# A change to a kernel

A Trainium2 kernel in raw Bass. Each change is traced through the code before it is run; then its result is given, and at the end why.

## The inputs

From the reference program:

~~~python
kernel_name = 'mk_dlrm_tower_d1_rec_r8_303dd6'
~~~

The reference program's inputs, by name, type and shape:

~~~text
dense_ctx: float32 [1024, 16]
ids: int32 [1024, 32]
tbl_0: float32 [12500, 64]
tbl_1: float32 [125000, 64]
tbl_2: float32 [1000, 64]
tbl_3: float32 [12500, 64]
tbl_4: float32 [12500, 64]
tbl_5: float32 [125000, 64]
tbl_6: float32 [12500, 64]
tbl_7: float32 [125000, 64]
tbl_8: float32 [1000, 64]
tbl_9: float32 [1000, 64]
tbl_10: float32 [1000, 64]
tbl_11: float32 [1000, 64]
tbl_12: float32 [1250, 64]
tbl_13: float32 [1000, 64]
tbl_14: float32 [1250, 64]
tbl_15: float32 [12500, 64]
tbl_16: float32 [1250, 64]
tbl_17: float32 [1000, 64]
tbl_18: float32 [12500, 64]
tbl_19: float32 [1250, 64]
tbl_20: float32 [12500, 64]
tbl_21: float32 [12500, 64]
tbl_22: float32 [1250, 64]
tbl_23: float32 [1000, 64]
tbl_24: float32 [1250, 64]
tbl_25: float32 [1250, 64]
tbl_26: float32 [1000, 64]
tbl_27: float32 [1000, 64]
tbl_28: float32 [1000, 64]
tbl_29: float32 [1000, 64]
tbl_30: float32 [1000, 64]
tbl_31: float32 [1000, 64]
W_top1: float32 [512, 512]
b_top1: float32 [512]
W_top2: float32 [512, 256]
b_top2: float32 [256]
W_top3: float32 [256, 1]
L0_rec_kernel: float32 [64, 496, 64]
~~~

## The kernel

This version passes the check below.

~~~python
from contextlib import ExitStack
import numpy as np
import concourse.bass as bass
from concourse import mybir
F32 = mybir.dt.float32
I32 = mybir.dt.int32
ALU = mybir.AluOpType
ACT = mybir.ActivationFunctionType
AX_X = mybir.AxisListType.X
P = 128
FIELDS = 32
EMBED = 64
BATCH = 1024
DENSE = 16
HID1, HID2 = 512, 256
TILES = BATCH // P
PAIRS = FIELDS * (FIELDS - 1) // 2
HALVES = 2
SLOTS = 8
BANK = SLOTS * EMBED
GROUPS = 4
GROUP = FIELDS // GROUPS
GROUP_PAIRS = GROUP // 2
def full(m, c):
    return [(m, SLOTS * c, SLOTS, 0)]
def ragged(*pieces):
    block, at = [], 0
    for m in pieces:
        first = m // GROUP_PAIRS * GROUP
        block.append((m, first, 2 * m - first, at))
        at += 2 * m - first
    assert at == SLOTS
    return block
DIAGONAL = [(2 * s + half, s, half) for half in range(HALVES) for s in range(SLOTS)]
def plan_blocks():
    def fulls(m):
        return [full(m, c) for c in range(m // GROUP_PAIRS)]
    blocks = [
        ragged(1, 3), *fulls(4), *fulls(5), ragged(2, 6), *fulls(6), *fulls(7), ragged(5, 7),
        *fulls(8), *fulls(9), *fulls(10), *fulls(11), ragged(9, 11),
        *fulls(12), *fulls(13), *fulls(14)[:1], ragged(10, 14), *fulls(14)[1:],
        *fulls(15)[:1], ragged(13, 15), DIAGONAL, *fulls(15)[1:]]
    order = "STTSTTS" "STTSSTTSS" "STTSSTTSSTTSSTT"
    plan = list(zip(blocks, [kind == "T" for kind in order], strict=True))
    assert all(len(b) == 1 and b[0][2] == SLOTS for b, turned in plan if turned)
    return plan
PLAN = plan_blocks()
BLOCKS = [b for b, _ in PLAN]
TURNED = [t for _, t in PLAN]
NB = len(BLOCKS)
NT = sum(TURNED)
NS = NB - NT
T_INDEX = [sum(TURNED[:n]) for n in range(NB)]
S_INDEX = [n - T_INDEX[n] for n in range(NB)]
TURNED_AT = [n for n in range(NB) if TURNED[n]]
FIRST_PARTS = [(0, 4), (4, 6), (6, 8), (8, 10), (10, 12), (12, 14), (14, 16)]
PARTS = [(0, 8), (8, 12), (12, 16)]
def part_of(parts, n):
    return next(p for p, (_, stop) in enumerate(parts) if max(piece[0] for piece in BLOCKS[n]) < stop)
LOW = SLOTS // 2
ON_DVE = 4
USLOTS = 3
SRING = 5
TRING = 13
EMBS = 2
GATHER_AT = [
    ("u", 6), ("u", 7), ("u", 9), ("mlp", 0), ("u", 10), ("u", 11), ("u", 13), ("mlp", 2), ("u", 14), ("u", 15),
    ("u", 17), ("u", 18), ("mlp", 3), ("u", 19), ("u", 20), ("u", 22), ("u", 23), ("pick", 1), ("u", 24), ("u", 25),
    ("pick", 4), ("pick", 7), ("u", 27), ("u", 29), ("u", 30), ("pick", 10)]
OWN_GATHER_AT = [
    ("u", 0), ("u", 2), ("u", 3), ("u", 4), ("pick", 12), ("pick", 15)]
FIRST_GATHERS = {16: ("turn", 0, 1), 18: ("u", 0, 2), 20: ("turn", 0, 2), 23: ("u", 0, 4), 24: ("u", 0, 5),
                 27: ("u", 0, 6), 29: ("turn", 0, 3), 31: ("u", 0, 7)}
assert len(GATHER_AT) + len(OWN_GATHER_AT) == FIELDS
OWED = 5
def gather_step(t, f):
    early = f < len(GATHER_AT)
    tile, step = (t - 1, GATHER_AT[f]) if early else (t, OWN_GATHER_AT[f - len(GATHER_AT)])
    if tile == 0 and step[0] == "mlp":
        step = ("u", MLP_STEPS_AT[step[1]])
    return tile, step
def gather_at(t, f):
    tile, (kind, at) = gather_step(t, f)
    if kind == "pick":
        at = PICKS_AT[at // PORTION]
    if kind == "mlp":
        at = MLP_STEPS_AT[at]
    return tile * NB + at
def gathers_due(at):
    return sum(gather_at(t, f) <= at for t in range(1, TILES) for f in range(FIELDS))
def places(n):
    if BLOCKS[n] is DIAGONAL:
        return [(half * SLOTS + s, 2 * m, 2 * m + 1) for m, s, half in DIAGONAL]
    return [(half * SLOTS + at + d, i0 + d, 2 * m + half)
            for half in range(HALVES) for m, i0, w, at in BLOCKS[n] for d in range(w)]
def act_slots(n):
    return [s for s, _, _ in places(n) if s < HALVES * SLOTS - ON_DVE]
ACT_COLUMN = [sum(len(act_slots(k)) for k in range(n) if not TURNED[k]) for n in range(NB)]
ON_ACT = sum(len(act_slots(n)) for n in range(NB) if not TURNED[n])
STRAIGHT = ON_ACT + NS * ON_DVE
S_CHUNKS = (STRAIGHT + DENSE) // P
T_CHUNKS = NT * HALVES * SLOTS // P
CHUNKS = S_CHUNKS + T_CHUNKS
QUAD = 32
PICK = T_CHUNKS * P
assert (STRAIGHT + DENSE) % P == 0 and (NT * HALVES * SLOTS) % P == 0 and CHUNKS == 4
def sum_place(b, half, d):
    return d % T_CHUNKS, QUAD * (half * HALVES + d // T_CHUNKS), b
def pair_row(i, j):
    return i * (2 * FIELDS - i - 1) // 2 + j - i - 1
def w1_rows():
    rows = [None] * (T_CHUNKS * P)
    for n in range(NB):
        if TURNED[n]:
            (m, i0, _, _), = BLOCKS[n]
            for half in range(HALVES):
                for d in range(SLOTS):
                    chunk, quad, place = sum_place(T_INDEX[n], half, d // 2)
                    rows[chunk * P + quad + 2 * place + d % 2] = pair_row(i0 + d, 2 * m + half)
    straight = [n for n in range(NB) if not TURNED[n]]
    rows += [pair_row(i, j) for n in straight for s, i, j in places(n) if s in act_slots(n)]
    rows += [pair_row(i, j) for n in straight for s, i, j in places(n) if s not in act_slots(n)]
    return rows + list(range(PAIRS, PAIRS + DENSE))
K_PER_LOAD = 2
K_WITH_PART = [4, 6, 8, 10, 12, 14, 16]
FIRST_TURN_AT = {0: 0, 1: 1, 3: 2, 7: 3, 11: 4, 16: 5, 21: 6}
EARLY_TURN_AT = 26
TURN_AT = {5: 1, 13: 2}
def slot_uses():
    uses = []
    for t in range(TILES):
        for n in range(NB):
            if t == 0 and n in FIRST_TURN_AT:
                uses.append(("turn", 0, FIRST_TURN_AT[n]))
            uses.append(("u", t, n))
            if t > 0 and n in TURN_AT:
                uses.append(("turn", t, TURN_AT[n]))
            if t + 1 < TILES and n == EARLY_TURN_AT:
                uses.append(("turn", t + 1, 0))
    return uses
SLOT_USE = {use: at for at, use in enumerate(slot_uses())}
def used(t, n):
    return SLOT_USE["u", t, n] + 1
def turned(t, n):
    return SLOT_USE["turn", t, part_of(PARTS if t else FIRST_PARTS, n)] + 1
assert all(turned(t, n) < used(t, n) for t in range(TILES) for n in range(NB))
PORTION = NT // 4
LATE_SPREAD_AT, HIDDEN1_AT, LATE_HIDDEN1_AT, HIDDEN2_AT, SUMS_AT, LATE_SUMS_AT, SPREAD_AT = 5, 9, 13, 18, 23, 26, 30
LAST_SPREAD_AT = 28
PICKS_AT = [SUMS_AT, LATE_SUMS_AT, SPREAD_AT, LATE_SPREAD_AT]
MLP_STEPS_AT = [HIDDEN1_AT, HIDDEN1_AT, LATE_HIDDEN1_AT, HIDDEN2_AT]
STEPS = 3
LOGIT = CHUNKS - 1
def build(nc, ids, tables, k_pairs, dense, w1, b1, w2, b2, w3, ident, pick, out):
    with ExitStack() as ctx:
        def sb(name, shape, dt=F32):
            return ctx.enter_context(nc.sbuf_tensor(name, shape, dt))
        def sem(name):
            return ctx.enter_context(nc.semaphore(name))
        k_sb = sb("k_sb", [P, NB * BANK])
        emb = [sb(f"emb{u}", [P, FIELDS * EMBED]) for u in range(EMBS)]
        emb_t = [sb(f"emb_t{u}", [P, FIELDS // 2, P]) for u in range(2)]
        prod_s = [sb(f"prod_s{s}", [P, HALVES * BANK]) for s in range(SRING)]
        prod_t = [sb(f"prod_t{s}", [P, HALVES * BANK]) for s in range(TRING)]
        h0 = [sb(f"h0_{t}", [P, STRAIGHT + DENSE]) for t in range(TILES)]
        h0_t = sb("h0_t", [P, CHUNKS, P])
        h1_t = sb("h1_t", [P, 4, P])
        h2_t = sb("h2_t", [P, 2, P])
        y_row = sb("y_row", [1, BATCH])
        w1_sb = sb("w1_sb", [P, 4, HID1])
        w2_sb = sb("w2_sb", [P, 4, HID2])
        w3_sb = sb("w3_sb", [P, 2])
        b1_sb = sb("b1_sb", [P, 4])
        b2_sb = sb("b2_sb", [P, 2])
        id_sb = sb("id_sb", [P, P])
        pick_sb = sb("pick_sb", [P, 62])
        ids_sb = sb("ids_sb", [P, TILES, FIELDS], I32)
        u_ps = [ctx.enter_context(nc.psum_tensor(f"u_ps{s}", [P, HALVES * BANK], F32)) for s in range(USLOTS)]
        side_ps = ctx.enter_context(nc.psum_tensor("side_ps", [P, 4, P], F32))
        acc_ps = ctx.enter_context(nc.psum_tensor("acc_ps", [P, 2, 2 * P], F32))
        first_ids_loaded = sem("first_ids_loaded")
        ids_loaded = sem("ids_loaded")
        id_loaded = sem("id_loaded")
        pick_loaded = sem("pick_loaded")
        weights_loaded = sem("weights_loaded")
        dense_loaded = sem("dense_loaded")
        first_gathered = [sem(f"first_gathered{p}") for p in range(len(FIRST_PARTS))]
        gathered = [[sem(f"gathered{b}_{p}") for p in range(len(PARTS))] for b in range(EMBS)]
        k_loaded = [sem(f"k_loaded{c}") for c in range(K_WITH_PART[-1])]
        issued = sem("issued")
        slot_filled = sem("slot_filled")
        slot_emptied = sem("slot_emptied")
        summed_v = sem("summed_v")
        summed_a = sem("summed_a")
        acc_copied = sem("acc_copied")
        picked = sem("picked")
        mlp_mm = sem("mlp_mm")
        mlp_step = sem("mlp_step")
        logit_mm = sem("logit_mm")
        side_copied = sem("side_copied")
        last_turned = sem("last_turned")
        last_copied = sem("last_copied")
        last_h1_mm = sem("last_h1_mm")
        last_h1_a = sem("last_h1_a")
        last_h1_v = sem("last_h1_v")
        last_h2_mm = sem("last_h2_mm")
        last_h2_a = sem("last_h2_a")
        last_h2_v = sem("last_h2_v")
        y_copied = sem("y_copied")
        stored = sem("stored")
        last = TILES - 1
        h1_ps = [u_ps[SLOT_USE["u", last, n] % USLOTS][:, half * BANK:half * BANK + P]
                 for n in (NB - 3, NB - 2) for half in range(2)]
        h2_ps = [u_ps[SLOT_USE["u", last, NB - 1] % USLOTS][:, half * BANK:half * BANK + P] for half in range(2)]
        spread_ps = acc_ps[:, (last + 1) % 2].rearrange("p (c b) -> p c b", c=S_CHUNKS)
        block = ctx.enter_context(nc.Block())
        @block.gpsimd
        def _(pool):
            pool.wait_ge(first_ids_loaded, 16)
            for t in range(TILES):
                if t == 1:
                    pool.wait_ge(ids_loaded, 16)
                for f in range(FIELDS):
                    parts = PARTS if t else FIRST_PARTS
                    part = next(p for p, (_, stop) in enumerate(parts) if f < 2 * stop)
                    arrived = gathered[t % EMBS][part] if t else first_gathered[part]
                    if t > 0:
                        tile, (kind, at) = gather_step(t, f)
                        if kind == "u":
                            pool.wait_ge(slot_filled, used(tile, at))
                        elif kind == "pick":
                            of = tile - 1 if at >= 3 * PORTION else tile
                            pool.wait_ge(picked, of * NT + at + 1)
                        else:
                            pool.wait_ge(mlp_step, (tile - 1) * len(MLP_STEPS_AT) + at + 1)
                    elif f in FIRST_GATHERS:
                        pool.wait_ge(slot_emptied, SLOT_USE[FIRST_GATHERS[f]] + 1)
                    nc.gpsimd.indirect_dma_start(
                        emb[t % EMBS][:, f * EMBED:(f + 1) * EMBED], None, tables[f],
                        bass.IndirectOffsetOnAxis(ap=ids_sb[:, t, f:f + 1], axis=0),
                    ).then_inc(arrived, 16)
                    if t > 0:
                        pool.nop().then_inc(issued, 1)
        @block.sync
        def _(sp):
            by_tile = ids.rearrange("(t p) f -> p t f", p=P)
            sp.dma_start(ids_sb[:, 0], by_tile[:, 0]).then_inc(first_ids_loaded, 16)
            sp.dma_start(id_sb[:], ident).then_inc(id_loaded, 16)
            sp.dma_start(ids_sb[:, 1:], by_tile[:, 1:]).then_inc(ids_loaded, 16)
            c = 0
            for p, stop in enumerate(K_WITH_PART):
                while c < stop:
                    if c == 1 or (c > 1 and c == K_WITH_PART[p - 1]):
                        first, last = FIRST_PARTS[p]
                        sp.wait_ge(first_gathered[p], 16 * 2 * (last - first))
                    cols = slice(c * K_PER_LOAD * BANK, min((c + 1) * K_PER_LOAD, NB) * BANK)
                    sp.dma_start(k_sb[:, cols], k_pairs[:, cols]).then_inc(k_loaded[c], 16)
                    c += 1
            sp.dma_start(pick_sb[:], pick).then_inc(pick_loaded, 16)
            for t in range(TILES):
                sp.dma_start(h0[t][:, STRAIGHT:], dense[bass.ts(t, P), :]).then_inc(dense_loaded, 16)
            sp.dma_start(w1_sb[:], w1.rearrange("(c p) n -> p c n", p=P)).then_inc(weights_loaded, 16)
            sp.dma_start(w2_sb[:], w2.rearrange("(c p) n -> p c n", p=P)).then_inc(weights_loaded, 16)
            sp.dma_start(w3_sb[:], w3).then_inc(weights_loaded, 16)
            sp.dma_start(b1_sb[:], b1).then_inc(weights_loaded, 16)
            sp.dma_start(b2_sb[:], b2).then_inc(weights_loaded, 16)
            for t in range(TILES):
                sp.wait_ge(y_copied, t + 1)
                sp.dma_start(out[:, bass.ts(t, P)], y_row[:, bass.ts(t, P)]).then_inc(stored, 16)
            sp.wait_ge(stored, 16 * TILES)
        @block.scalar
        def _(act):
            def sum_block(t, n):
                act.wait_ge(slot_emptied, used(t, n))
                product = prod_s[(t * NS + S_INDEX[n]) % SRING]
                for at, s in enumerate(act_slots(n)):
                    slot = product[:, s * EMBED:(s + 1) * EMBED]
                    column = ACT_COLUMN[n] + at
                    done = nc.scalar.activation(slot, slot, ACT.Copy, accum_out=acc_ps[:, t % 2, column:column + 1])
                done.then_inc(summed_a, 1)
            def copy_acc(t):
                act.wait_ge(summed_a, (t + 1) * NS)
                nc.scalar.activation(h0[t][:, :ON_ACT], acc_ps[:, t % 2, :ON_ACT], ACT.Copy).then_inc(acc_copied, 1)
            def copy_spread(t):
                act.wait_ge(mlp_mm, 3 * t + 1)
                nc.scalar.activation(h0_t[:], side_ps[:], ACT.Copy).then_inc(side_copied, 1)
            def hidden1(t):
                act.wait_ge(mlp_mm, 3 * t + 2)
                for m in range(4):
                    done = nc.scalar.activation(h1_t[:, m], side_ps[:, m], ACT.Relu, bias=b1_sb[:, m:m + 1])
                done.then_inc(side_copied, 1)
            def hidden2(t):
                act.wait_ge(mlp_mm, 3 * t + 3)
                for m in range(2):
                    done = nc.scalar.activation(h2_t[:, m], side_ps[:, m], ACT.Relu, bias=b2_sb[:, m:m + 1])
                done.then_inc(side_copied, 1)
            def copy_logit(t):
                act.wait_ge(logit_mm, t + 1)
                if t + 1 < TILES:
                    act.wait_ge(picked, (t + 1) * NT + PORTION)
                nc.scalar.activation(y_row[:, bass.ts(t, P)], side_ps[0:1, LOGIT], ACT.Copy).then_inc(y_copied, 1)
            for t in range(TILES):
                if t == 1:
                    act.wait_ge(weights_loaded, 80)
                for n in range(NB):
                    if not TURNED[n]:
                        sum_block(t, n)
                    if t > 0 and n == 0:
                        copy_acc(t - 1)
                    if t > 0 and n == LATE_SPREAD_AT:
                        copy_spread(t - 1)
                    if t > 0 and n == LATE_HIDDEN1_AT:
                        hidden1(t - 1)
                    if t > 0 and n == HIDDEN2_AT:
                        hidden2(t - 1)
                    if t > 0 and n == SUMS_AT:
                        copy_logit(t - 1)
            copy_acc(last)
            act.wait_ge(last_turned, 1)
            nc.scalar.activation(h0_t[:, T_CHUNKS:], spread_ps, ACT.Copy).then_inc(last_copied, 1)
            act.wait_ge(picked, TILES * NT)
            nc.scalar.activation(h0_t[:, :T_CHUNKS], side_ps[:, :T_CHUNKS], ACT.Copy).then_inc(last_copied, 1)
            for m in (0, 2):
                act.wait_ge(last_h1_mm, m + 1)
                nc.scalar.activation(h1_t[:, m], h1_ps[m], ACT.Relu, bias=b1_sb[:, m:m + 1]).then_inc(last_h1_a, 1)
            act.wait_ge(last_h2_mm, 1)
            nc.scalar.activation(h2_t[:, 0], h2_ps[0], ACT.Relu, bias=b2_sb[:, 0:1]).then_inc(last_h2_a, 1)
            copy_logit(last)
        @block.vector
        def _(dve):
            def copy_turned(t, part):
                at = SLOT_USE["turn", t, part]
                dve.wait_ge(slot_filled, at + 1)
                first, last = FIRST_PARTS[part] if t == 0 else PARTS[part]
                turned_half = u_ps[at % USLOTS][:].rearrange("p (h m b) -> p m h b", h=HALVES, b=P // 2)
                nc.vector.tensor_copy(emb_t[t % 2][:, first:last, :].rearrange("p m (h b) -> p m h b", h=HALVES),
                                      turned_half[:, :last - first]).then_inc(slot_emptied, 1)
            def multiply(t, n):
                at = SLOT_USE["u", t, n]
                dve.wait_ge(slot_filled, at + 1)
                u = u_ps[at % USLOTS][:].rearrange("p (h x) -> p h x", h=HALVES)
                if TURNED[n]:
                    at = t * NT + T_INDEX[n]
                    if at >= TRING:
                        dve.wait_ge(picked, at - TRING + 1)
                    (_, i0, _, _), = BLOCKS[n]
                    low = emb_t[t % 2][:, i0 // 2:i0 // 2 + LOW, :].rearrange("p k b -> p (k b)")
                    done = nc.vector.tensor_tensor(
                        prod_t[at % TRING][:].rearrange("p (h x) -> p h x", h=HALVES), u,
                        low.unsqueeze(1).to_broadcast([P, HALVES, BANK]), ALU.mult)
                else:
                    at = t * NS + S_INDEX[n]
                    if at >= SRING:
                        dve.wait_ge(summed_a, at - SRING + 1)
                        dve.wait_ge(summed_v, at - SRING + 1)
                    product = prod_s[at % SRING][:].rearrange("p (h x) -> p h x", h=HALVES)
                    if BLOCKS[n] is DIAGONAL:
                        by_four = emb[t % EMBS][:].rearrange("p (s f e) -> p f s e", f=4, e=EMBED)
                        done = nc.vector.tensor_tensor(
                            product.rearrange("p h (s e) -> p h s e", e=EMBED),
                            u.rearrange("p h (s e) -> p h s e", e=EMBED), by_four[:, 1:3], ALU.mult)
                        done.then_inc(slot_emptied, 1)
                        return
                    for _, i0, w, s in BLOCKS[n]:
                        cols = slice(s * EMBED, (s + w) * EMBED)
                        low = emb[t % EMBS][:, i0 * EMBED:(i0 + w) * EMBED]
                        done = nc.vector.tensor_tensor(
                            product[:, :, cols], u[:, :, cols],
                            low.unsqueeze(1).to_broadcast([P, HALVES, w * EMBED]), ALU.mult)
                done.then_inc(slot_emptied, 1)
            def sum_block(t, n):
                dve.wait_ge(slot_emptied, used(t, n))
                product = prod_s[(t * NS + S_INDEX[n]) % SRING]
                cols = slice((HALVES * SLOTS - ON_DVE) * EMBED, HALVES * SLOTS * EMBED)
                column = ON_ACT + S_INDEX[n] * ON_DVE
                nc.vector.tensor_reduce(h0[t][:, column:column + ON_DVE],
                                        product[:, cols].rearrange("p (n e) -> p n e", e=EMBED), AX_X, ALU.add,
                                        ).then_inc(summed_v, 1)
            for t in range(TILES):
                for n in range(NB):
                    if t == 0 and n in FIRST_TURN_AT:
                        copy_turned(0, FIRST_TURN_AT[n])
                    multiply(t, n)
                    if t > 0 and n in TURN_AT:
                        copy_turned(t, TURN_AT[n])
                    if t + 1 < TILES and n == EARLY_TURN_AT:
                        copy_turned(t + 1, 0)
                    if n > 0 and not TURNED[n - 1]:
                        sum_block(t, n - 1)
                if not TURNED[NB - 1]:
                    sum_block(t, NB - 1)
            dve.wait_ge(weights_loaded, 80)
            for m in (1, 3):
                dve.wait_ge(last_h1_mm, m + 1)
                nc.vector.tensor_scalar(h1_t[:, m], h1_ps[m], b1_sb[:, m:m + 1], 0.0, ALU.add, ALU.max,
                                        ).then_inc(last_h1_v, 1)
            dve.wait_ge(last_h2_mm, 2)
            nc.vector.tensor_scalar(h2_t[:, 1], h2_ps[1], b2_sb[:, 1:2], 0.0, ALU.add, ALU.max).then_inc(last_h2_v, 1)
        @block.tensor
        def _(pe):
            def slot_free(at):
                if at >= USLOTS:
                    pe.wait_ge(slot_emptied, at - USLOTS + 1)
                return u_ps[at % USLOTS]
            def turn_part(t, part):
                if t == 0:
                    first, stop = FIRST_PARTS[part]
                    pe.wait_ge(first_gathered[part], 16 * 2 * (stop - first))
                else:
                    first, stop = PARTS[part]
                    fills = t // EMBS if t % EMBS == 0 else t // EMBS + 1
                    pe.wait_ge(gathered[t % EMBS][part], 16 * 2 * (stop - first) * fills)
                u = slot_free(SLOT_USE["turn", t, part])
                for m in range(first, stop):
                    for half in range(HALVES):
                        rows = slice(half * P // 2, (half + 1) * P // 2)
                        at = half * BANK + (m - first) * P // 2
                        done = nc.tensor.transpose(u[:, at:at + P // 2],
                                                   emb[t % EMBS][rows, 2 * m * EMBED:(2 * m + 2) * EMBED],
                                                   id_sb[rows, rows])
                done.then_inc(slot_filled, 1)
            def block_u(t, n):
                due = gathers_due(t * NB + n - OWED)
                if due > gathers_due(t * NB + n - OWED - 1):
                    pe.wait_ge(issued, due)
                pe.wait_ge(slot_emptied, turned(t, n))
                u = slot_free(SLOT_USE["u", t, n])
                if t == 0:
                    pe.wait_ge(k_loaded[n // K_PER_LOAD], 16)
                if BLOCKS[n] is DIAGONAL:
                    for m, s, half in sorted(DIAGONAL):
                        rows = slice(half * EMBED, (half + 1) * EMBED)
                        done = nc.tensor.matmul(
                            u[:, half * BANK + s * EMBED:half * BANK + (s + 1) * EMBED], emb_t[t % 2][rows, m],
                            k_sb[rows, n * BANK + s * EMBED:n * BANK + (s + 1) * EMBED], start=True, stop=True)
                    done.then_inc(slot_filled, 1)
                    return
                for m, _, w, s in BLOCKS[n]:
                    if TURNED[n]:
                        for d in range(LOW):
                            for half in range(HALVES):
                                rows = slice(half * EMBED, (half + 1) * EMBED)
                                done = nc.tensor.matmul(
                                    u[:, half * BANK + d * P:half * BANK + (d + 1) * P],
                                    k_sb[rows, n * BANK + d * P:n * BANK + (d + 1) * P],
                                    emb_t[t % 2][rows, m], start=True, stop=True)
                        continue
                    for half in range(HALVES):
                        rows = slice(half * EMBED, (half + 1) * EMBED)
                        done = nc.tensor.matmul(
                            u[:, half * BANK + s * EMBED:half * BANK + (s + w) * EMBED],
                            emb_t[t % 2][rows, m],
                            k_sb[rows, n * BANK + s * EMBED:n * BANK + (s + w) * EMBED], start=True, stop=True)
                done.then_inc(slot_filled, 1)
            def pick_sums(t, first, stop):
                for b in range(first, stop):
                    at = t * NT + b
                    pe.wait_ge(slot_emptied, used(t, TURNED_AT[b]))
                    for half in range(HALVES):
                        for d in range(0, LOW, T_CHUNKS):
                            _, quad, place = sum_place(b, half, d)
                            cols = slice(half * BANK + d * P, half * BANK + d * P + PICK)
                            done = nc.tensor.matmul(
                                side_ps[quad:quad + QUAD, :T_CHUNKS].rearrange("p c b -> p (c b)"),
                                pick_sb[:, 30 - 2 * place:62 - 2 * place], prod_t[at % TRING][:, cols],
                                start=(b == 0), stop=(b == NT - 1))
                    done.then_inc(picked, 1)
            def sums(t):
                if t > 0:
                    logit(t - 1)
                pick_sums(t, 0, PORTION)
            def late_sums(t):
                if t > 0:
                    pe.wait_ge(y_copied, t)
                pick_sums(t, PORTION, 2 * PORTION)
            def late_spread(t):
                pick_sums(t, 3 * PORTION, NT)
                spread_straight(t, side_ps[:, T_CHUNKS:]).then_inc(mlp_mm, 1)
            def spread_straight(t, to):
                pe.wait_ge(summed_v, (t + 1) * NS)
                pe.wait_ge(acc_copied, t + 1)
                for c in range(S_CHUNKS):
                    done = nc.tensor.transpose(to[:, c], h0[t][:, c * P:(c + 1) * P], id_sb[:])
                return done
            def hidden1(t, portion):
                if portion == 0:
                    pe.wait_ge(side_copied, STEPS * t + 1)
                for m in range(2 * portion, 2 * portion + 2):
                    for c in range(4):
                        done = nc.tensor.matmul(side_ps[:, m], w1_sb[:, c, m * P:(m + 1) * P], h0_t[:, c],
                                                start=(c == 0), stop=(c == 3))
                    if m == 3:
                        done.then_inc(mlp_mm, 1)
                    else:
                        done.then_inc(mlp_step, 1)
            def hidden2(t):
                pe.wait_ge(side_copied, STEPS * t + 2)
                for m in range(2):
                    for c in range(4):
                        done = nc.tensor.matmul(side_ps[:, m], w2_sb[:, c, m * P:(m + 1) * P], h1_t[:, c],
                                                start=(c == 0), stop=(c == 3))
                    if m == 1:
                        done.then_inc(mlp_mm, 1)
                    else:
                        done.then_inc(mlp_step, 1)
            def logit(t):
                pe.wait_ge(side_copied, STEPS * t + 3)
                logit_sums().then_inc(logit_mm, 1)
            def logit_sums():
                for c in range(2):
                    done = nc.tensor.matmul(side_ps[0:1, LOGIT], w3_sb[:, c:c + 1], h2_t[:, c],
                                            start=(c == 0), stop=(c == 1))
                return done
            def last_hidden1(c):
                pe.wait_ge(slot_emptied, used(last, NB - 2))
                for m in range(4):
                    done = nc.tensor.matmul(h1_ps[m], w1_sb[:, c, m * P:(m + 1) * P], h0_t[:, c],
                                            start=(c == T_CHUNKS), stop=(c == T_CHUNKS - 1))
                    if c == T_CHUNKS - 1:
                        done.then_inc(last_h1_mm, 1)
            def last_hidden2():
                pe.wait_ge(slot_emptied, used(last, NB - 1))
                for c in range(4):
                    if c % 2 == 0:
                        pe.wait_ge(last_h1_a, c // 2 + 1)
                    else:
                        pe.wait_ge(last_h1_v, c // 2 + 1)
                    for m in range(2):
                        done = nc.tensor.matmul(h2_ps[m], w2_sb[:, c, m * P:(m + 1) * P], h1_t[:, c],
                                                start=(c == 0), stop=(c == 3))
                        if c == 3:
                            done.then_inc(last_h2_mm, 1)
            pe.wait_ge(id_loaded, 16)
            for t in range(TILES):
                if t == 1:
                    pe.wait_ge(weights_loaded, 80)
                    pe.wait_ge(dense_loaded, 16 * TILES)
                for n in range(NB):
                    if t == 0 and n in FIRST_TURN_AT:
                        turn_part(0, FIRST_TURN_AT[n])
                    block_u(t, n)
                    if t > 0:
                        if n == LATE_SPREAD_AT:
                            late_spread(t - 1)
                        if n == HIDDEN1_AT:
                            hidden1(t - 1, 0)
                        if n == LATE_HIDDEN1_AT:
                            hidden1(t - 1, 1)
                        if n == HIDDEN2_AT:
                            hidden2(t - 1)
                        if n in TURN_AT:
                            turn_part(t, TURN_AT[n])
                    if n == SUMS_AT:
                        if t == 0:
                            pe.wait_ge(pick_loaded, 16)
                        sums(t)
                    if n == LATE_SUMS_AT:
                        late_sums(t)
                    if n == EARLY_TURN_AT and t + 1 < TILES:
                        turn_part(t + 1, 0)
                    if n == (SPREAD_AT if t + 1 < TILES else LAST_SPREAD_AT):
                        pick_sums(t, 2 * PORTION, 3 * PORTION)
            pick_sums(last, 3 * PORTION, NT - 1)
            spread_straight(last, spread_ps).then_inc(last_turned, 1)
            pick_sums(last, NT - 1, NT)
            pe.wait_ge(last_copied, 1)
            for c in range(T_CHUNKS, CHUNKS):
                last_hidden1(c)
            pe.wait_ge(last_copied, 2)
            for c in range(T_CHUNKS):
                last_hidden1(c)
            last_hidden2()
            pe.wait_ge(last_h2_a, 1)
            pe.wait_ge(last_h2_v, 1)
            logit_sums().then_inc(logit_mm, 1)
def by_partition(v):
    return np.ascontiguousarray(np.asarray(v).reshape(-1, P).T)
def k_by_block(k):
    blocks = np.empty((HALVES, EMBED, NB, SLOTS, EMBED), k.dtype)
    for n in range(NB):
        for s, i, j in places(n):
            pair = k[:, pair_row(i, j)]
            swapped = BLOCKS[n] is DIAGONAL and s < SLOTS
            blocks[s // SLOTS, :, n, s % SLOTS] = pair.T if swapped else pair
    return blocks.reshape(HALVES * EMBED, NB * BANK)
def kernel(**inputs):
    import concourse.bacc as bacc
    from concourse.bass_utils import run_bass_kernel_spmd
    pick = np.zeros((P, 62), np.float32)
    pick[:EMBED, 30] = 1
    pick[EMBED:, 31] = 1
    arrays = {
        "ids": np.asarray(inputs["ids"]),
        "k_pairs": np.ascontiguousarray(k_by_block(np.asarray(inputs["L0_rec_kernel"]))),
        "dense": np.asarray(inputs["dense_ctx"]),
        "w1": np.asarray(inputs["W_top1"])[w1_rows()],
        "b1": by_partition(inputs["b_top1"]),
        "w2": np.asarray(inputs["W_top2"]),
        "b2": by_partition(inputs["b_top2"]),
        "w3": by_partition(inputs["W_top3"]),
        "ident": np.eye(P, dtype=np.float32),
        "pick": pick,
    }
    for f in range(FIELDS):
        arrays[f"tbl_{f}"] = np.asarray(inputs[f"tbl_{f}"])
    nc = bacc.Bacc("TRN2", target_bir_lowering=False, num_devices=1)
    ap = {n: nc.dram_tensor(n, a.shape, mybir.dt.from_np(a.dtype), kind="ExternalInput").ap()
          for n, a in arrays.items()}
    out = nc.dram_tensor("out", (1, BATCH), F32, kind="ExternalOutput").ap()
    build(nc, ap["ids"], [ap[f"tbl_{f}"] for f in range(FIELDS)], ap["k_pairs"], ap["dense"],
          ap["w1"], ap["b1"], ap["w2"], ap["b2"], ap["w3"], ap["ident"], ap["pick"], out)
    r = run_bass_kernel_spmd(nc, [arrays], core_ids=[0])
    return r.results[0]["out"].reshape(BATCH, 1)
~~~

## The check

Each version is built for the chip and then run in the instruction-level simulator with its race detector on. The run must end, and the outputs must be finite and agree with the reference within bounds. A version can fail by a data race, a semaphore race, a deadlock, NaN or inf, wrong values, a read of memory that it has not written, or a refusal by the build. The simulator fills memory that was never written with NaN and refuses most reads of bytes that still belong to an earlier tile. The race detector takes semaphore waits and drains, with what follows from them, as order. Queue order serves between TensorE's matmuls and transposes, except in the row-tile case below; on another engine it does not order a compute instruction's write after an earlier compute instruction's read, whatever the distance. It also counts as data races, when nothing orders them, two engines on one PSUM bank and 32-partition quadrant, reads included; two matmuls from different row tiles of one tiling mode into one bank and quadrant; and two Pool instructions in which different Q7 cores both read or both write the same 16 partitions, the cores being counted from each operand's start partition. A wait on an engine's compute instruction covers its earlier compute instructions. Most reads of SBUF or PSUM bytes last written under another tensor's name are refused, padding included.

## Change 1, to the kernel above

~~~diff
--- before.py
+++ after.py
@@ -1,4 +1,5 @@
 from contextlib import ExitStack
+from dataclasses import dataclass
 import numpy as np
 import concourse.bass as bass
 from concourse import mybir
@@ -21,28 +22,34 @@
 GROUPS = 4
 GROUP = FIELDS // GROUPS
 GROUP_PAIRS = GROUP // 2
+@dataclass(frozen=True)
+class Work:
+    lower: tuple
+    upper: tuple
+    products: tuple
+    slots: int = SLOTS
+    def pieces(self):
+        both = [(0, *p) for p in self.lower], [(1, *p) for p in self.upper]
+        return [p for k in range(2) for side in both for p in side[k:k + 1]]
 def full(m, c):
-    return [(m, SLOTS * c, SLOTS, 0)]
-def ragged(*pieces):
-    block, at = [], 0
-    for m in pieces:
-        first = m // GROUP_PAIRS * GROUP
-        block.append((m, first, 2 * m - first, at))
-        at += 2 * m - first
-    assert at == SLOTS
-    return block
-DIAGONAL = [(2 * s + half, s, half) for half in range(HALVES) for s in range(SLOTS)]
+    return Work(((m, 0, SLOTS),), ((m, 0, SLOTS),), ((0, SLOTS, SLOTS * c, SLOTS * c),))
+def own_first(g):
+    m, f = GROUP_PAIRS * g, GROUP * g
+    return Work(((m + 1, 0, 3), (m + 2, 3, 4)), ((m + 1, 0, 2), (m + 2, 2, 5)),
+                ((0, 2, f, f), (2, 1, f + 3, f + 4), (3, 4, f, f)), 7)
+def own_last(g):
+    m, f = GROUP_PAIRS * g, GROUP * g
+    return Work(((m, 0, 1), (m + 3, 1, 6)), ((m + 3, 0, 7),), ((0, 1, f + 1, f + 6), (1, 6, f, f)), 7)
 def plan_blocks():
     def fulls(m):
         return [full(m, c) for c in range(m // GROUP_PAIRS)]
     blocks = [
-        ragged(1, 3), *fulls(4), *fulls(5), ragged(2, 6), *fulls(6), *fulls(7), ragged(5, 7),
-        *fulls(8), *fulls(9), *fulls(10), *fulls(11), ragged(9, 11),
-        *fulls(12), *fulls(13), *fulls(14)[:1], ragged(10, 14), *fulls(14)[1:],
-        *fulls(15)[:1], ragged(13, 15), DIAGONAL, *fulls(15)[1:]]
-    order = "STTSTTS" "STTSSTTSS" "STTSSTTSSTTSSTT"
+        own_first(0), own_last(0), *fulls(4), *fulls(5), *fulls(6), own_first(1), *fulls(7), own_last(1),
+        *fulls(8), *fulls(9), *fulls(10), own_first(2), *fulls(11), own_last(2),
+        *fulls(12), *fulls(13), *fulls(14), own_first(3), *fulls(15)[:2], own_last(3), *fulls(15)[2:]]
+    order = "SSSTTSSSTSSTTTST" "TSTSSSTTTSTSTTST"
     plan = list(zip(blocks, [kind == "T" for kind in order], strict=True))
-    assert all(len(b) == 1 and b[0][2] == SLOTS for b, turned in plan if turned)
+    assert all(len(b.products) == 1 for b, turned in plan if turned)
     return plan
 PLAN = plan_blocks()
 BLOCKS = [b for b, _ in PLAN]
@@ -50,13 +57,14 @@
 NB = len(BLOCKS)
 NT = sum(TURNED)
 NS = NB - NT
+K_AT = [EMBED * sum(b.slots for b in BLOCKS[:n]) for n in range(NB + 1)]
 T_INDEX = [sum(TURNED[:n]) for n in range(NB)]
 S_INDEX = [n - T_INDEX[n] for n in range(NB)]
 TURNED_AT = [n for n in range(NB) if TURNED[n]]
 FIRST_PARTS = [(0, 4), (4, 6), (6, 8), (8, 10), (10, 12), (12, 14), (14, 16)]
 PARTS = [(0, 8), (8, 12), (12, 16)]
 def part_of(parts, n):
-    return next(p for p, (_, stop) in enumerate(parts) if max(piece[0] for piece in BLOCKS[n]) < stop)
+    return next(p for p, (_, stop) in enumerate(parts) if max(piece[0] for piece in BLOCKS[n].lower) < stop)
 LOW = SLOTS // 2
 ON_DVE = 4
 USLOTS = 3
@@ -64,13 +72,14 @@
 TRING = 13
 EMBS = 2
 GATHER_AT = [
-    ("u", 6), ("u", 7), ("u", 9), ("mlp", 0), ("u", 10), ("u", 11), ("u", 13), ("mlp", 2), ("u", 14), ("u", 15),
-    ("u", 17), ("u", 18), ("mlp", 3), ("u", 19), ("u", 20), ("u", 22), ("u", 23), ("pick", 1), ("u", 24), ("u", 25),
-    ("pick", 4), ("pick", 7), ("u", 27), ("u", 29), ("u", 30), ("pick", 10)]
+    ("u", 9), ("u", 10), ("u", 12), ("mlp", 2), ("u", 13), ("u", 14), ("u", 15), ("u", 17), ("u", 18), ("mlp", 3),
+    ("u", 19), ("u", 21), ("u", 22), ("pick", 0), ("pick", 3), ("u", 24), ("u", 26), ("pick", 4), ("pick", 7),
+    ("u", 28), ("u", 29), ("u", 31), ("pick", 10)]
 OWN_GATHER_AT = [
-    ("u", 0), ("u", 2), ("u", 3), ("u", 4), ("pick", 12), ("pick", 15)]
-FIRST_GATHERS = {16: ("turn", 0, 1), 18: ("u", 0, 2), 20: ("turn", 0, 2), 23: ("u", 0, 4), 24: ("u", 0, 5),
-                 27: ("u", 0, 6), 29: ("turn", 0, 3), 31: ("u", 0, 7)}
+    ("u", 0), ("u", 1), ("u", 3), ("pick", 15), ("u", 4), ("u", 5), ("u", 6), ("u", 8), ("mlp", 0)]
+FIRST_GATHERS = {16: ("turn", 0, 1), 18: ("u", 0, 3), 20: ("turn", 0, 2), 23: ("u", 0, 5), 24: ("u", 0, 7),
+                 25: ("u", 0, 8), 26: ("u", 0, 9), 27: ("u", 0, 10), 28: ("u", 0, 11), 29: ("u", 0, 12),
+                 30: ("u", 0, 13), 31: ("u", 0, 14)}
 assert len(GATHER_AT) + len(OWN_GATHER_AT) == FIELDS
 OWED = 5
 def gather_step(t, f):
@@ -89,12 +98,15 @@
 def gathers_due(at):
     return sum(gather_at(t, f) <= at for t in range(1, TILES) for f in range(FIELDS))
 def places(n):
-    if BLOCKS[n] is DIAGONAL:
-        return [(half * SLOTS + s, 2 * m, 2 * m + 1) for m, s, half in DIAGONAL]
-    return [(half * SLOTS + at + d, i0 + d, 2 * m + half)
-            for half in range(HALVES) for m, i0, w, at in BLOCKS[n] for d in range(w)]
+    b = BLOCKS[n]
+    found = []
+    for half, side in enumerate((b.lower, b.upper)):
+        with_k = {at + d: 2 * m + half for m, at, w in side for d in range(w)}
+        other = {p[0] + d: p[2 + half] + d for p in b.products for d in range(p[1])}
+        found += [(half * SLOTS + s, with_k[s], other[s]) for s in range(b.slots)]
+    return found
 def act_slots(n):
-    return [s for s, _, _ in places(n) if s < HALVES * SLOTS - ON_DVE]
+    return [s for s, _, _ in places(n)][:HALVES * BLOCKS[n].slots - ON_DVE]
 ACT_COLUMN = [sum(len(act_slots(k)) for k in range(n) if not TURNED[k]) for n in range(NB)]
 ON_ACT = sum(len(act_slots(n)) for n in range(NB) if not TURNED[n])
 STRAIGHT = ON_ACT + NS * ON_DVE
@@ -107,25 +119,24 @@
 def sum_place(b, half, d):
     return d % T_CHUNKS, QUAD * (half * HALVES + d // T_CHUNKS), b
 def pair_row(i, j):
+    i, j = min(i, j), max(i, j)
     return i * (2 * FIELDS - i - 1) // 2 + j - i - 1
 def w1_rows():
     rows = [None] * (T_CHUNKS * P)
     for n in range(NB):
         if TURNED[n]:
-            (m, i0, _, _), = BLOCKS[n]
-            for half in range(HALVES):
-                for d in range(SLOTS):
-                    chunk, quad, place = sum_place(T_INDEX[n], half, d // 2)
-                    rows[chunk * P + quad + 2 * place + d % 2] = pair_row(i0 + d, 2 * m + half)
+            for s, j, i in places(n):
+                chunk, quad, place = sum_place(T_INDEX[n], s // SLOTS, s % SLOTS // 2)
+                rows[chunk * P + quad + 2 * place + s % 2] = pair_row(i, j)
     straight = [n for n in range(NB) if not TURNED[n]]
     rows += [pair_row(i, j) for n in straight for s, i, j in places(n) if s in act_slots(n)]
     rows += [pair_row(i, j) for n in straight for s, i, j in places(n) if s not in act_slots(n)]
     return rows + list(range(PAIRS, PAIRS + DENSE))
 K_PER_LOAD = 2
 K_WITH_PART = [4, 6, 8, 10, 12, 14, 16]
-FIRST_TURN_AT = {0: 0, 1: 1, 3: 2, 7: 3, 11: 4, 16: 5, 21: 6}
-EARLY_TURN_AT = 26
-TURN_AT = {5: 1, 13: 2}
+FIRST_TURN_AT = {0: 0, 2: 1, 4: 2, 8: 3, 12: 4, 18: 5, 23: 6}
+EARLY_TURN_AT = 27
+TURN_AT = {3: 1, 12: 2}
 def slot_uses():
     uses = []
     for t in range(TILES):
@@ -145,8 +156,8 @@
     return SLOT_USE["turn", t, part_of(PARTS if t else FIRST_PARTS, n)] + 1
 assert all(turned(t, n) < used(t, n) for t in range(TILES) for n in range(NB))
 PORTION = NT // 4
-LATE_SPREAD_AT, HIDDEN1_AT, LATE_HIDDEN1_AT, HIDDEN2_AT, SUMS_AT, LATE_SUMS_AT, SPREAD_AT = 5, 9, 13, 18, 23, 26, 30
-LAST_SPREAD_AT = 28
+LATE_SPREAD_AT, HIDDEN1_AT, LATE_HIDDEN1_AT, HIDDEN2_AT, SUMS_AT, LATE_SUMS_AT, SPREAD_AT = 3, 8, 12, 18, 23, 27, 31
+LAST_SPREAD_AT = 29
 PICKS_AT = [SUMS_AT, LATE_SUMS_AT, SPREAD_AT, LATE_SPREAD_AT]
 MLP_STEPS_AT = [HIDDEN1_AT, HIDDEN1_AT, LATE_HIDDEN1_AT, HIDDEN2_AT]
 STEPS = 3
@@ -157,7 +168,7 @@
             return ctx.enter_context(nc.sbuf_tensor(name, shape, dt))
         def sem(name):
             return ctx.enter_context(nc.semaphore(name))
-        k_sb = sb("k_sb", [P, NB * BANK])
+        k_sb = sb("k_sb", [P, K_AT[NB]])
         emb = [sb(f"emb{u}", [P, FIELDS * EMBED]) for u in range(EMBS)]
         emb_t = [sb(f"emb_t{u}", [P, FIELDS // 2, P]) for u in range(2)]
         prod_s = [sb(f"prod_s{s}", [P, HALVES * BANK]) for s in range(SRING)]
@@ -253,7 +264,7 @@
                     if c == 1 or (c > 1 and c == K_WITH_PART[p - 1]):
                         first, last = FIRST_PARTS[p]
                         sp.wait_ge(first_gathered[p], 16 * 2 * (last - first))
-                    cols = slice(c * K_PER_LOAD * BANK, min((c + 1) * K_PER_LOAD, NB) * BANK)
+                    cols = slice(K_AT[c * K_PER_LOAD], K_AT[min((c + 1) * K_PER_LOAD, NB)])
                     sp.dma_start(k_sb[:, cols], k_pairs[:, cols]).then_inc(k_loaded[c], 16)
                     c += 1
             sp.dma_start(pick_sb[:], pick).then_inc(pick_loaded, 16)
@@ -303,6 +314,8 @@
                 if t == 1:
                     act.wait_ge(weights_loaded, 80)
                 for n in range(NB):
+                    if t > 0 and n == SUMS_AT:
+                        copy_logit(t - 1)
                     if not TURNED[n]:
                         sum_block(t, n)
                     if t > 0 and n == 0:
@@ -313,8 +326,6 @@
                         hidden1(t - 1)
                     if t > 0 and n == HIDDEN2_AT:
                         hidden2(t - 1)
-                    if t > 0 and n == SUMS_AT:
-                        copy_logit(t - 1)
             copy_acc(last)
             act.wait_ge(last_turned, 1)
             nc.scalar.activation(h0_t[:, T_CHUNKS:], spread_ps, ACT.Copy).then_inc(last_copied, 1)
@@ -343,7 +354,7 @@
                     at = t * NT + T_INDEX[n]
                     if at >= TRING:
                         dve.wait_ge(picked, at - TRING + 1)
-                    (_, i0, _, _), = BLOCKS[n]
+                    (_, _, i0, _), = BLOCKS[n].products
                     low = emb_t[t % 2][:, i0 // 2:i0 // 2 + LOW, :].rearrange("p k b -> p (k b)")
                     done = nc.vector.tensor_tensor(
                         prod_t[at % TRING][:].rearrange("p (h x) -> p h x", h=HALVES), u,
@@ -354,24 +365,21 @@
                         dve.wait_ge(summed_a, at - SRING + 1)
                         dve.wait_ge(summed_v, at - SRING + 1)
                     product = prod_s[at % SRING][:].rearrange("p (h x) -> p h x", h=HALVES)
-                    if BLOCKS[n] is DIAGONAL:
-                        by_four = emb[t % EMBS][:].rearrange("p (s f e) -> p f s e", f=4, e=EMBED)
-                        done = nc.vector.tensor_tensor(
-                            product.rearrange("p h (s e) -> p h s e", e=EMBED),
-                            u.rearrange("p h (s e) -> p h s e", e=EMBED), by_four[:, 1:3], ALU.mult)
-                        done.then_inc(slot_emptied, 1)
-                        return
-                    for _, i0, w, s in BLOCKS[n]:
+                    by_field = emb[t % EMBS][:].rearrange("p (f e) -> p f e", e=EMBED)
+                    for s, w, lower, upper in BLOCKS[n].products:
                         cols = slice(s * EMBED, (s + w) * EMBED)
-                        low = emb[t % EMBS][:, i0 * EMBED:(i0 + w) * EMBED]
-                        done = nc.vector.tensor_tensor(
-                            product[:, :, cols], u[:, :, cols],
-                            low.unsqueeze(1).to_broadcast([P, HALVES, w * EMBED]), ALU.mult)
+                        if lower == upper:
+                            low = emb[t % EMBS][:, lower * EMBED:(lower + w) * EMBED]
+                            low = low.unsqueeze(1).to_broadcast([P, HALVES, w * EMBED])
+                        else:
+                            low = by_field[:, lower:upper + 1:upper - lower]
+                        done = nc.vector.tensor_tensor(product[:, :, cols], u[:, :, cols], low, ALU.mult)
                 done.then_inc(slot_emptied, 1)
             def sum_block(t, n):
                 dve.wait_ge(slot_emptied, used(t, n))
                 product = prod_s[(t * NS + S_INDEX[n]) % SRING]
-                cols = slice((HALVES * SLOTS - ON_DVE) * EMBED, HALVES * SLOTS * EMBED)
+                stop = (SLOTS + BLOCKS[n].slots) * EMBED
+                cols = slice(stop - ON_DVE * EMBED, stop)
                 column = ON_ACT + S_INDEX[n] * ON_DVE
                 nc.vector.tensor_reduce(h0[t][:, column:column + ON_DVE],
                                         product[:, cols].rearrange("p (n e) -> p n e", e=EMBED), AX_X, ALU.add,
@@ -427,30 +435,21 @@
                 u = slot_free(SLOT_USE["u", t, n])
                 if t == 0:
                     pe.wait_ge(k_loaded[n // K_PER_LOAD], 16)
-                if BLOCKS[n] is DIAGONAL:
-                    for m, s, half in sorted(DIAGONAL):
+                if TURNED[n]:
+                    (m, _, _), = BLOCKS[n].lower
+                    for d in range(LOW):
+                        for half in range(HALVES):
+                            rows = slice(half * EMBED, (half + 1) * EMBED)
+                            done = nc.tensor.matmul(
+                                u[:, half * BANK + d * P:half * BANK + (d + 1) * P],
+                                k_sb[rows, K_AT[n] + d * P:K_AT[n] + (d + 1) * P],
+                                emb_t[t % 2][rows, m], start=True, stop=True)
+                else:
+                    for half, m, s, w in BLOCKS[n].pieces():
                         rows = slice(half * EMBED, (half + 1) * EMBED)
                         done = nc.tensor.matmul(
-                            u[:, half * BANK + s * EMBED:half * BANK + (s + 1) * EMBED], emb_t[t % 2][rows, m],
-                            k_sb[rows, n * BANK + s * EMBED:n * BANK + (s + 1) * EMBED], start=True, stop=True)
-                    done.then_inc(slot_filled, 1)
-                    return
-                for m, _, w, s in BLOCKS[n]:
-                    if TURNED[n]:
-                        for d in range(LOW):
-                            for half in range(HALVES):
-                                rows = slice(half * EMBED, (half + 1) * EMBED)
-                                done = nc.tensor.matmul(
-                                    u[:, half * BANK + d * P:half * BANK + (d + 1) * P],
-                                    k_sb[rows, n * BANK + d * P:n * BANK + (d + 1) * P],
-                                    emb_t[t % 2][rows, m], start=True, stop=True)
-                        continue
-                    for half in range(HALVES):
-                        rows = slice(half * EMBED, (half + 1) * EMBED)
-                        done = nc.tensor.matmul(
-                            u[:, half * BANK + s * EMBED:half * BANK + (s + w) * EMBED],
-                            emb_t[t % 2][rows, m],
-                            k_sb[rows, n * BANK + s * EMBED:n * BANK + (s + w) * EMBED], start=True, stop=True)
+                            u[:, half * BANK + s * EMBED:half * BANK + (s + w) * EMBED], emb_t[t % 2][rows, m],
+                            k_sb[rows, K_AT[n] + s * EMBED:K_AT[n] + (s + w) * EMBED], start=True, stop=True)
                 done.then_inc(slot_filled, 1)
             def pick_sums(t, first, stop):
                 for b in range(first, stop):
@@ -576,13 +575,13 @@
 def by_partition(v):
     return np.ascontiguousarray(np.asarray(v).reshape(-1, P).T)
 def k_by_block(k):
-    blocks = np.empty((HALVES, EMBED, NB, SLOTS, EMBED), k.dtype)
+    blocks = np.empty((HALVES * EMBED, K_AT[NB]), k.dtype)
     for n in range(NB):
-        for s, i, j in places(n):
-            pair = k[:, pair_row(i, j)]
-            swapped = BLOCKS[n] is DIAGONAL and s < SLOTS
-            blocks[s // SLOTS, :, n, s % SLOTS] = pair.T if swapped else pair
-    return blocks.reshape(HALVES * EMBED, NB * BANK)
+        for s, with_k, other in places(n):
+            pair = k[:, pair_row(with_k, other)]
+            half, at = s // SLOTS, K_AT[n] + s % SLOTS * EMBED
+            blocks[half * EMBED:(half + 1) * EMBED, at:at + EMBED] = pair if with_k > other else pair.T
+    return blocks
 def kernel(**inputs):
     import concourse.bacc as bacc
     from concourse.bass_utils import run_bass_kernel_spmd
~~~

### Trace

1. Hunks in order.
   - Import and `Work`: block descriptions with `lower`, `upper`, `products`, `slots`.
   - `full`, `own_first`, `own_last`, `plan_blocks`: a new block list and a new S/T order.
   - `K_AT`: column offsets of `k_sb`. `part_of` reads `.lower` only.
   - `GATHER_AT`, `OWN_GATHER_AT`, `FIRST_GATHERS`: Pool waits on `slot_filled`, `picked`, `mlp_step`, `slot_emptied`.
   - `places`, `act_slots`, `pair_row`, `w1_rows`: slots to pairs, and `acc_ps`/`h0` columns.
   - Turn and MLP positions: PE, ACT and DVE order over `u_ps` and `side_ps`.
   - `k_sb` size and load columns.
   - ACT: `copy_logit` moves ahead of the block sum.
   - DVE multiply and `sum_block`: new operand views and the 7-slot end.
   - PE `block_u`: matmuls by `pieces()`.
   - `k_by_block`: host layout, with `pair.T` for some slots.

2. Does the plan build? The blocks number 8 (0–7), 10 (8–17) and 14 (18–31), so 32; the order string is 16+16. T falls on 3, 4, 8, 11, 12, 13, 15, 16, 18, 22, 23, 24, 26, 28, 29, 31. Each is a `full`, so the assert holds. NT=16, NS=16. S blocks are eight fulls and eight own blocks: `ON_ACT` = 8·12 + 8·10 = 176, `STRAIGHT` = 176+64 = 240, and with 16 dense columns 256. `S_CHUNKS`=2 and `CHUNKS`=4, so the assert holds. The 176 accumulator columns fit the 256 of one `acc_ps` half.

3. Is every pair there once? For g=0, `own_first` lower is field 2 in slots 0–2 and field 4 in 3–6; upper is field 3 in 0–1 and field 5 in 2–6. Products give others 0,1; 3 (lower) and 4 (upper); 0..3. Pairs: 2 with 0,1,3; 4 with 0–3; 3 with 0,1; 5 with 4 and 0–3. `own_last` gives 0-1, 6 with 0–5, 7 with 6 and 0–5. That is 28 distinct pairs. Four groups give 112, and fulls give 24·16 = 384: total 496 = `PAIRS`.

4. Which orientation of K? The matmul contracts the field named `with_k`. The old diagonal transposed where the smaller field was contracted; `pair if with_k > other else pair.T` does exactly that. It covers 2-3 (contracted 2) and 0-1 (contracted 0). `pair_row` now sorts, so `w1_rows` is insensitive to naming. A 7-slot block has ACT slots 0–6, 8, 9, 10, and DVE takes 11–14; `stop = (8+7)*64`, minus 256, starts at slot 11. They agree, and slot 7 is never read.

5. K storage: 64·(24·8+8·7) = 15872 columns, equal to 31·512, so SBUF does not grow. Sixteen loads use `K_AT[2c]` to `K_AT[2c+2]`; c=15 ends at `K_AT[32]`. Block n waits `k_loaded[n // 2]`, which covers its whole width.

6. PE banks. Could two row tiles meet in one bank? `pieces()` yields half 0, half 1, half 0, half 1; half 0 contracts rows 0–63 and writes columns 0–511, half 1 rows 64–127 and columns 512–1023. Each 2 KiB bank sees one row tile per block. Each piece is `start=True, stop=True` on disjoint columns, and as the Trainium skill's PSUM page states, `first_mm` clears bits over the bank and not data, so the earlier piece's numbers stay.

7. DVE operands. For products (2,1,f+3,f+4), `by_field[:, f+3:f+5:1]` is [P,2,64]; for (0,1,f+1,f+6), `f+1:f+7:5` selects f+1 and f+6, also [P,2,64]. At g=3 the stop is 31, inside 32. `u[:, :, cols]` is [P,2,64]. One input is PSUM and one SBUF, which is legal since only one tensor comes from PSUM. Whether the slicer takes a step whose span is not a multiple is not printed; ordinary slice meaning gives two entries.

8. Are those `emb` fields gathered? `own_last(g)` reads up to field f+6, pair m+3, and its `lower` contains m+3, so `part_of` names that part. PE waits `turned(t, n)`, whose turn followed the gather wait, and DVE waits PE's `slot_filled`. Upper never has a larger m than lower, so reading `.lower` alone loses nothing.

9. Turns at t=0: part 1 before block 2 (m=4), part 2 before 4 (m=6), part 3 before 8, part 4 before 12 (m=10), part 5 before 18 (m=12), part 6 before 23; block 24 is m=14. For t>0: part 1 after block 3, needed at 8; part 2 after 12, needed at 18. The assert holds, and PE, DVE and `slot_uses` share one order.

10. First gathers: field 18 waits u3 and field 16 turn 1, needed by turn 3 before block 8. Field 23 waits u5, needed before 12. Fields 24–27 wait u7–u10, needed before 18; 28–31 wait u11–u14, needed before 23. SP's load c=12 (blocks 24, 25) waits part 5, hence u10; c=14 waits part 6, hence u14. No cycle.

11. Later gathers: 23+9 = 32. Positions run 9,10,12,12,13,14,15,17,18,18,19,21,22,23,23,24,26,27,27,28,29,31,31, then 0,1,3,3,4,5,6,8,8: monotone, so `issued` counts match. Turn 0 after block 27 needs fields 0–15; the last waits u24. Turn 1 at 3 needs field 23, which waits u0. Turn 2 at 12 needs field 31, which waits mlp 0, issued by PE at 8. Pick 15 waits `picked` of tile t−1, given at block 3. `OWED`=5 puts each wait behind its producer.
    - Overwrite of `emb[t % 2]`: the first gather waits u9 of t−1, whose slot wait implies DVE finished tile t−2.

12. Rings. `prod_t`: T index 12 (block 26) needs `picked` 16t, given at block 3; index 15 (block 31) needs 16t+3, given by block 23's four picks. `prod_s`: block 25 is S index 13 and needs index 8, block 14, summed before ACT reaches 23.

13. `side_ps`: copy_spread at 3, then hidden1 at 8 and 12 behind `side_copied`, hidden2 at 18, logit and picks at 23. `copy_logit` waits `picked` for those four; PE's next write, `late_sums` at 27, waits `y_copied`. Block 23 is T, so the ACT move passes no sum. In the last tile, picks 8–11 at block 29 need blocks up to 24.
    - `acc_ps` reuse: DVE's ring wait before block (t,0) needs S index 11 of t−1, behind `copy_acc(t-2)`, so the overwrite is ordered.

14. Ending: h1 uses slots of blocks 29 and 30, h2 of 31; no turn intervenes, so the three are distinct, and the waits `used(last, NB-2)` and `NB-1` stand. Block 30's DVE sum comes at n=31.

15. No fault is found. The riskiest new access is DVE's stepped read of `emb` in the own blocks; `pe.wait_ge(slot_emptied, turned(t, n))` followed by `slot_filled` closes it. The remaining doubt is the slicer's handling of step 5 and the retuned schedule. The forecast is a pass.

Verdict before the run: it passes the check (chance of passing: 90 in 100).

### Result

The version deadlocked.

~~~text
DeadlockException: Deadlock detected!
simulate(): machine quiescent with 18 timeline(s) still parked — deadlock:
  Core 0: DVE waits for PE, PE waits for PL, PL waits for DVE.
  Core 0: DVE is stuck at I-3069 (EventSemaphore, just before kernel.py:376): slot_filled (Sem136) is 19 and must be >= 20. PE I-4442 (Matmult, kernel.py:450) would add 1, but comes 5 instructions after I-4437, where PE is stuck; 264 more instructions would add to it.
  Core 0: PE is stuck at I-4437 (EventSemaphore, just before kernel.py:450): issued (Sem135) is 0 and must be >= 1. PL I-166 (EventSemaphore, just before kernel.py:249) would add 1, but comes 5 instructions after I-159, where PL
~~~

## Trying a fix

PE is stuck in `pe.wait_ge(issued, due)`, with `issued` 0 of 1; DVE wants `slot_filled` 20 and has 19. With the new turn positions, `SLOT_USE["u", 0, 14]` is 19, so PE stands before block 14. `GATHER_AT[0]` is `("u", 9)` and `OWED` is 5, so block 14 waits until tile 1's field 0 is issued. Pool's queue first needs tile 0's field 31, and `31: ("u", 0, 14)` waits for `slot_emptied` 20, DVE's product of that same block. The message is cut at Pool's wait, so its being this one is likely. That entry set the cycle off. The last first-gather must wait for a block before 14. The other entries stop at block 13; moving this one keeps the steady gather schedule.

~~~diff
--- before.py
+++ after.py
@@ -80,5 +80,5 @@
 FIRST_GATHERS = {16: ("turn", 0, 1), 18: ("u", 0, 3), 20: ("turn", 0, 2), 23: ("u", 0, 5), 24: ("u", 0, 7),
                  25: ("u", 0, 8), 26: ("u", 0, 9), 27: ("u", 0, 10), 28: ("u", 0, 11), 29: ("u", 0, 12),
-                 30: ("u", 0, 13), 31: ("u", 0, 14)}
+                 30: ("u", 0, 13), 31: ("u", 0, 13)}
 assert len(GATHER_AT) + len(OWN_GATHER_AT) == FIELDS
 OWED = 5
~~~

Field 31 now waits for `slot_emptied` 19, which DVE reaches from blocks that PE has already filled, so Pool issues it and then tile 1's field 0, whose `slot_filled` wait for block 9 is met. Tile 0's buffer is fresh, so the earlier gather overwrites nothing. Turn 6 and load 14 still follow all their fields. The remaining risk is a second fault in the retuned later tiles; a recount of rings, picks and `side_ps` waits finds none. Chance of passing: 88 in 100.

The patched version passed the check.

The run confirms that moving field 31's wait to block 13 ends the deadlock; the patched version was not run on a chip. It cures the fault and keeps the rest of the change, giving up one block of spacing between fields 30 and 31. "must wait for a block before 14" holds while `OWED` is 5 and `GATHER_AT[0]` is `("u", 9)`; raising `OWED` to 6 would break this cycle too, but that was not run. Pool's wait can be read off although its line is cut: the message says that PL waits for DVE, Pool's only waits on DVE's increments are those of `FIRST_GATHERS`, and with DVE stopped before its twentieth slot only field 31's wait for 20 is unmet.

## Why change 1 failed

The deciding rule comes from the code: each engine's stream runs in order, so an increment behind a blocked wait never fires. The first `issued` increment follows every gather of tile 0, so PE may wait for it only before a block later than any that those gathers wait for. In the first kernel field 31 waited on block 7, while PE first asked for `issued` at block 6+5=11. A chip would hang too: the Trainium skill's page on debugging hangs lists unsatisfiable semaphore waits as a cause.

The trace in hindsight. Step 11 is where it went wrong: "`OWED`=5 puts each wait behind its producer". For `issued` it checked only that the positions were monotone. The producer is Pool's nop, not block 9, and it also sits behind every tile-0 gather. Step 10 listed "28–31 wait u11–u14" and ended "No cycle", having tested those waits against PE's turns and SP's loads but not against the PE wait on `issued`.

The printed numbers were enough: 9+5=14 is the block before which PE stops, and step 10 had field 31 waiting on block 14 itself. PE's wait stands before that block's matmuls, so equality already deadlocks.

The stepped slice doubted in steps 7 and 15 was no fault: the patched version keeps that line and passes. Step 15's other doubt, the retuned schedule, was where the fault lay. Step 6 gives the order of `pieces()` wrongly for some blocks: `own_last` yields half 0, half 1, half 0, and a full block yields half 0, half 1. Its conclusion stands, since each half still keeps to its own bank. The other recounted figures hold: block totals, the 496 pairs, 15872 columns, and the ring indices in step 12.

To carry over. When a retuning moves waits on an in-order queue, take each increment that another engine waits on, list every earlier wait in the producer's queue (those of the previous tile included), and compare their block numbers with the block at which the consumer stops.
